# A change to a kernel

A Trainium2 kernel in raw Bass. Each change is traced through the code before it is run; then its result is given, and at the end why.

## The inputs

The reference program's inputs, by name, type and shape:

~~~text
L0_attn_X: float32 [2, 4096, 256]
L0_attn_W_in: float32 [1288, 256]
L0_attn_conv_w: float32 [768, 4]
L0_attn_conv_b: float32 [768]
L0_attn_dt_bias: float32 [8]
L0_attn_A_log: float32 [8]
L0_attn_D: float32 [8]
L0_attn_norm_w: float32 [512]
L0_attn_W_out: float32 [256, 512]
L0_ffn_gate_w: float32 [256, 64]
L0_ffn_shared_gate_w: float32 [256, 1]
L0_ffn_shared_gate_up_w: float32 [256, 1024]
L0_ffn_shared_down_w: float32 [512, 256]
L0_ffn_expert_gate_up_w: float32 [64, 256, 256]
L0_ffn_expert_down_w: float32 [64, 128, 256]
~~~

## The kernel

This version passes the check below. Parts that the changes do not touch are left out, as marked.

~~~python
import numpy as np
import concourse.bass as bass
from concourse import mybir
from concourse.alu_op_type import AluOpType as ALU
from contextlib import ExitStack
F32 = mybir.dt.float32
F32R = mybir.dt.float32r
BF16 = mybir.dt.bfloat16
U32 = mybir.dt.uint32
ACT = mybir.ActivationFunctionType
AX = mybir.AxisListType
P = 128
NB, LEN, DM = 2, 4096, 256
STEPS = LEN // P
TILES = NB * STEPS
TOK = NB * LEN
KD = DM // P
DI, NH, HD, NS = 512, 8, 64, 128
CONV = DI + 2 * NS
CT = CONV // P
TAPS = 4
HALO = TAPS - 1
KI = DI // P
ZA = DI // 2 - 5 * NH
EPS = 1e-5
NE, TOPK, CAP = 64, 8, 128
FI, FS = 128, 512
ROW = DM + NE
NEVER = -3.0e38
HALF = P // 2
SIDES = (slice(0, HALF), slice(HALF, P))
HEADS = NH // 2
BOUND, GRID, BURIED = 88.0, 12288.0, 32768.0
def is_number(j):
    return isinstance(j, int)
def plain(v):
    return v.bitcast(F32)
def follows(step):
    return not is_number(step) or step > 0
def build(nc, x_d, w_in_d, conv_w_d, conv_b_d, dt_bias_d, a_log_d, d_d, norm_w_d, w_out_d,
          gate_d, sgate_d, sgu_d, sdown_d, egu_d, edown_d, out_d):
    tokens_d = nc.dram_tensor("token_table", (TOK + CAP, ROW), F32, kind="Internal").ap()
    routed_d = nc.dram_tensor("routed_sum", (TOK + CAP, DM), F32, kind="Internal").ap()
    counts_d = nc.dram_tensor("count_table", ((TILES + 1) * NE, P), F32, kind="Internal").ap()
    shared_d = nc.dram_tensor("shared_rows", (STEPS // 4, P, NB * DM), F32, kind="Internal").ap()
    xnt_d = nc.dram_tensor("normed_transposed", (STEPS, P, KD * NB * P), F32, kind="Internal").ap()
    ctx = ExitStack()
    with ctx:
        def sb(name, shape, dt=F32):
            return ctx.enter_context(nc.sbuf_tensor(name, shape, dt))
        phase = []
        def sem(name):
            if not phase:
                phase.append(ExitStack())
            phase.append(phase[0].enter_context(nc.semaphore(name)))
            return phase[-1]
        def end_phase():
            numbers = sorted(s.num for s in phase[1:])
            starts = [n for n in numbers if n - 1 not in numbers]
            with nc.Block() as block:
                @block.sync
                def _(eng):
                    for n in starts:
                        end = n
                        while end in numbers:
                            end += 1
                        eng.sem_clear(range(n, end))
            phase.pop(0).close()
            phase.clear()
        def sems(name, n=2):
            return [sem(f"{name}{k}") for k in range(n)]
        x_all = sb("x_all", [P, NB, STEPS, DM])
        counts = sb("counts", [P, P])
        ends = sb("ends", [P, STEPS])
# ... lines 75 to 84 left out
        bank = [ctx.enter_context(nc.psum_tensor(f"bank{k}", [P, 512], F32)) for k in range(6)]
        bank_s = ctx.enter_context(nc.psum_tensor("bank_s", [P, 2, 512], F32))
        bank += [bank_s[:, k, :] for k in range(2)]
        memory = ExitStack()
        arena = [memory.enter_context(nc.sbuf_tensor("mamba_arena", [P, 17700], F32)), 0]
        def view(*shape):
            n = int(np.prod(shape))
            v = arena[0][:, arena[1]:arena[1] + n]
            arena[1] += n
            assert arena[1] <= arena[0].shape[1], arena[1]
            names = "abcd"[:len(shape)]
            if len(shape) > 1:
                v = v.rearrange(f"p ({' '.join(names)}) -> p {' '.join(names)}",
                                **{k: s for k, s in zip(names[1:], shape[1:])})
            return v
# ... lines 100 to 142 left out
        chosen = memory.enter_context(nc.sbuf_tensor("chosen", [P, NB, NE], BF16))
        def part(name, *shape):
            return memory.enter_context(nc.sbuf_tensor(name, [P, *shape], F32R))
        E_IN = 2 * DI + 2 * NS + NH
# ... lines 147 to 150 left out
        head_of = memory.enter_context(nc.sbuf_tensor("head_of", [P, HEADS], F32))
        run_t = memory.enter_context(nc.sbuf_tensor("run_t", [P, P], F32))
        run_parts = memory.enter_context(nc.sbuf_tensor("run_parts", [P, 4 * NB, 2, 2, HEADS], F32))
        row_kind = memory.enter_context(nc.sbuf_tensor("row_kind", [P, 2], F32))
        row_bank = memory.enter_context(nc.sbuf_tensor("row_bank", [P, 2, 2], F32))
        minus_fixed = memory.enter_context(nc.sbuf_tensor("minus_fixed", [P, 1], F32))
        a_all = memory.enter_context(nc.sbuf_tensor("a_all", [P, 6 * NH], F32))
        steps_a = a_all[:, 0:4 * NH].rearrange("p (m k j) -> p k m j", m=2 * NB, k=2)
        sp["a"] = a_all[:, 4 * NH:6 * NH].rearrange("p (b h) -> p b h", b=NB)
        wsgu_raw = x_all[:, 0, STEPS // 2:STEPS // 2 + KD * 2 * FS // DM, :].rearrange("p (k a) d -> p k (a d)", k=KD)
        wsdown_raw = x_all[:, 0, STEPS // 2 + KD * 2 * FS // DM:STEPS // 2 + KD * 2 * FS // DM + FS // P, :]
        scratch = arena[0][:, setup_start + KD * E_IN:]
        pair_of, row_pair, eights = scratch[:, 0:P], scratch[:, P:P + 1], scratch[:, P + 1:P + 17]
        fours = scratch[:, P + 17:P + 25]
        w_in_raw = arena[0][:, setup_start:setup_start + KD * E_IN].rearrange("p (k e) -> p k e", k=KD)
        zeros = memory.enter_context(nc.sbuf_tensor("zeros", [P, ROW], F32))
# ... lines 167 to 173 left out
        W_PIECES = (slice(DI + NH, DI + NH + 2 * P), slice(0, ZA + NH), slice(DI + NH + 2 * P, E_IN), slice(ZA + NH, DI + NH))
        def of_step(t, j):
            if is_number(j):
                return t[:, :, j]
            if len(t.shape) == 3:
                return t[:, :, bass.ds(j, 1)].rearrange("p b o -> p (b o)")
            return t[:, :, bass.ds(j, 1), :].rearrange("p b o d -> p b (o d)")
# ... lines 181 to 283 left out
        def by_quarter(v):
            return v.rearrange("p b (q j) -> p (b q) j", q=2)
        DEPTH_1, AHEAD = 5, 3
        def real(j):
            return not is_number(j) or 0 <= j < STEPS
        def shared_piece(gate_up, down, c):
            return gate_up[:, c // 2, (c % 2) * FS:(c % 2 + 1) * FS] if c < 4 else down[:, 2 * (c - 4):2 * (c - 4) + 2, :].rearrange("p k d -> p (k d)")
        def draining(i):
            return is_number(i) and i >= STEPS
        def flat(v):
            return v.rearrange("p h d -> p (h d)")
        def per_head(v):
            return v.unsqueeze(2).broadcast_to([P, NH, HD])
        def pipeline(eng, iteration):
            for i in range(DEPTH_1 + 2):
                iteration(i)
            with eng.Fori(DEPTH_1 + 2, STEPS - AHEAD) as i:
                iteration(i)
            for i in range(STEPS - AHEAD, STEPS + DEPTH_1):
                iteration(i)
        with nc.Block() as block:
            @block.sync
            def _(eng):
                def load(j):
                    eng.dma_start(of_step(x_all, j),
                                  x_d[:, bass.ds(j * P, P), :].rearrange("b p d -> p b d")).then_inc(x_loaded, 16)
                load(0)
                for piece, loaded in zip(W_PIECES, s_raw):
                    eng.dma_start(w_in_raw[:, :, piece], w_in_d.rearrange("(k p) e -> p k e", p=P)[:, :, piece]).then_inc(loaded, 16)
                eng.dma_start(conv_w, conv_w_d).then_inc(s_taps, 16)
                eng.dma_start(conv_b, conv_b_d.rearrange("p (c one) -> p c one", one=1)).then_inc(s_taps, 16)
                for b in range(NB):
                    eng.dma_start(a_neg[:, b, :], a_log_d.partition_broadcast(P)).then_inc(s_dt, 16)
                    eng.dma_start(dt_bias[:, b, :], dt_bias_d.partition_broadcast(P)).then_inc(s_dt, 16)
                for j in range(1, AHEAD):
                    eng.wait_ge(x_loaded, 16 * j)
                    load(j)
                eng.dma_start(w_out, w_out_d.rearrange("(k p) m -> p k m", p=P)).then_inc(s_late, 16)
                eng.dma_start(norm_w, norm_w_d.rearrange("p (k one) -> p k one", one=1)).then_inc(s_late, 16)
                eng.dma_start(d_skip, d_d.partition_broadcast(P)).then_inc(s_late, 16)
                eng.dma_start(w_gate[:, :, 0:NE], gate_d.rearrange("(k p) e -> p k e", p=P)).then_inc(s_late, 16)
                eng.dma_start(w_sgate, sgate_d).then_inc(s_late, 16)
                eng.wait_ge(x_loaded, 16 * AHEAD)
                eng.dma_start(wsgu_raw, sgu_d.rearrange("(k p) f -> p k f", p=P)).then_inc(wsgu_loaded, 16)
                eng.dma_start(wsdown_raw, sdown_d.rearrange("(k p) f -> p k f", p=P)).then_inc(wsdown_loaded, 16)
                eng.wait_ge(s_zero, 1)
                rows = (TOK + CAP) // P
                eng.dma_start(routed_d.rearrange("(p a) d -> p a d", p=P),
                              zeros[:, 0:DM].unsqueeze(1).broadcast_to([P, rows, DM])).then_inc(tables_zeroed, 16)
                eng.dma_start(tokens_d[TOK:TOK + CAP, :], zeros[:, :]).then_inc(tables_zeroed, 16)
                def iteration(i):
                    j0, j3, j4 = i, i - 3, i - 4
                    if real(i + AHEAD):
                        load(i + AHEAD)
                        eng.wait_ge(x_loaded, 16 * i + (16 * AHEAD + 16))
                        eng.nop(nofuse=True)
                    if real(j4):
                        eng.wait_ge(x2t_ready, j4 + 1)
                        eng.nop(nofuse=True)
                        eng.dma_start(xnt_d[bass.ds(j4, 1), :, :].rearrange("o p f -> (o p) f"), x2t.rearrange("p k b t -> p (k b t)")).then_inc(stored_xnt, 16)
                    if real(j3):
                        eng.wait_ge(x2_normed, j3 + 1)
                        eng.nop(nofuse=True)
                        for b in range(NB):
                            eng.dma_start(tokens_d[bass.ds(j3 * P + b * LEN, P), 0:DM], x2_norm[:, b, :]).then_inc(stored_rows, 16)
                    if real(j4):
                        eng.wait_ge(weights_ready, j4 + 1)
                        eng.nop(nofuse=True)
                        for b in range(NB):
                            eng.dma_start(tokens_d[bass.ds(j4 * P + b * LEN, P), DM:ROW], weights[:, b, :]).then_inc(stored_weights, 16)
                    if real(j4):
                        eng.wait_ge(counts_ready, j4 + 1)
                        eng.nop(nofuse=True)
                        for b in range(NB):
                            eng.dma_start(counts_d[bass.ds(j4 * NE + b * STEPS * NE, NE), :], counts[b * NE:(b + 1) * NE, :]).then_inc(counts_stored, 16)
                pipeline(eng, iteration)
                eng.wait_ge(counts_stored, 32 * STEPS)
                eng.wait_ge(tables_zeroed, 32)
                eng.wait_ge(stored_rows, 32 * STEPS)
                eng.wait_ge(stored_xnt, 16 * STEPS)
                eng.wait_ge(stored_weights, 32 * STEPS)
            @block.tensor
            def _(eng):
                def transpose(out, in_):
                    return nc.tensor.transpose(out, in_, identity[:, :])
                def terms(x, w):
                    return [(n, k, x[i], w[j]) for n, (k, i, j) in
                            enumerate((k, i, j) for k in range(KD) for i, j in ((0, 0), (0, 1), (1, 0)))]
                xnt, w_in, LAST = (xnt_hi, xnt_lo), (w_in_hi, w_in_lo), 3 * KD - 1
                def iteration(i):
                    j0, j1, j2, j3, j4 = i, i - 1, i - 2, i - 3, i - 4
# ... lines 375 to 417 left out
                    if real(j0):
# ... lines 419 to 421 left out
                        for n, k, x, w in terms(xnt, w_in):
                            last = nc.tensor.matmul(bank[2][:, 0:NB * (HALO + P)], w[:, k, DI + NH + 1 * P:DI + NH + 2 * P], x[:, k].rearrange("p b t -> p (b t)"),
                                                    start=n == 0, stop=n == LAST)
                        last.then_inc(projected1, 1)
                    if real(j0):
                        if real(j0 - 4):
                            eng.wait_ge(logit_ready, j0 - 3)
                        for n, k, x, w in terms(xnt, w_in):
                            last = nc.tensor.matmul(bank[4][:, 0:NB * (HALO + P)], w[:, k, DI + NH + 0 * P:DI + NH + 1 * P], x[:, k].rearrange("p b t -> p (b t)"),
                                                    start=n == 0, stop=n == LAST)
                        last.then_inc(projected0, 1)
                    if real(j0):
# ... lines 434 to 437 left out
                        for b in range(NB):
                            for n, k, x, w in terms(xnt, w_in):
                                last = nc.tensor.matmul(bank[1][:, b * (ZA + NH):(b + 1) * (ZA + NH)], x[:, k, b, HALO:], w[:, k, 0:ZA + NH], start=n == 0, stop=n == LAST)
                        last.then_inc(z_projected0, 1)
                    if real(j0):
                        if is_number(i) and i == 0:
                            eng.wait_ge(s_low, 3)
                        for n, k, x, w in terms(xnt, w_in):
                            last = nc.tensor.matmul(bank[5][:, 0:NB * (HALO + P)], w[:, k, DI + NH + 3 * P:DI + NH + 4 * P], x[:, k].rearrange("p b t -> p (b t)"),
                                                    start=n == 0, stop=n == LAST)
                        last.then_inc(projected3, 1)
                    if real(j0):
                        if real(j0 - 1):
                            eng.wait_ge(mix_ready1, j0)
                        for n, k, x, w in terms(xnt, w_in):
                            last = nc.tensor.matmul(bank[6][:, 0:NB * (HALO + P)], w[:, k, DI + NH + 2 * P:DI + NH + 3 * P], x[:, k].rearrange("p b t -> p (b t)"),
                                                    start=n == 0, stop=n == LAST)
                        last.then_inc(projected2, 1)
                    if real(j0):
                        for n, k, x, w in terms(xnt, w_in):
                            last = nc.tensor.matmul(bank[3][:, 0:NB * (HALO + P)], w[:, k, DI + NH + 4 * P:DI + NH + 5 * P], x[:, k].rearrange("p b t -> p (b t)"),
                                                    start=n == 0, stop=n == LAST)
                        last.then_inc(projected4, 1)
                    if real(j0):
                        for n, k, x, w in terms(xnt, w_in):
                            last = nc.tensor.matmul(bank[7][:, 0:NB * (HALO + P)], w[:, k, DI + NH + 5 * P:DI + NH + 6 * P], x[:, k].rearrange("p b t -> p (b t)"),
                                                    start=n == 0, stop=n == LAST)
                        last.then_inc(projected5, 1)
                    if real(j1):
# ... lines 467 to 492 left out
                    if real(j0):
# ... lines 494 to 497 left out
                        for n, k, x, w in terms(xnt, w_in):
                            last = nc.tensor.matmul(bank[0][:, 0:DI - ZA], x[:, k, 0, HALO:], w[:, k, ZA + NH:DI + NH], start=n == 0, stop=n == LAST)
                        last.then_inc(z_projected1, 1)
                    if real(j0):
# ... lines 502 to 526 left out
                    if real(j0):
                        if is_number(j0) and real(j0):
                            eng.wait_ge(conv_ready1, j0 + 1)
                        for n, k, x, w in terms(xnt, w_in):
                            last = nc.tensor.matmul(bank[6][:, 0:DI - ZA], x[:, k, 1, HALO:], w[:, k, ZA + NH:DI + NH], start=n == 0, stop=n == LAST)
                        last.then_inc(z_projected2, 1)
                    if real(j4):
# ... lines 534 to 581 left out
            def _(eng):
                def copy(out, in_):
                    return nc.scalar.activation(out, in_, ACT.Copy)
                def normalise(out, x, shift, scale):
                    for b in range(NB):
                        last = nc.scalar.activation(out[:, b, :], x[b], ACT.Identity, bias=shift[:, b:b + 1], scale=scale[:, b:b + 1])
                    return last
                def iteration(i):
# ... lines 590 to 601 left out
                    if real(j0):
                        eng.wait_ge(x_shift, j0 + 1)
                        x_now = of_step(x_all, j0)
                        normalise(x_norm, [x_now[:, b, :] for b in range(NB)], shift_x, rs_x).then_inc(x_normed, 1)
                    if is_number(i) and i == 0:
                        eng.wait_ge(s_raw[0], 16)
# ... lines 608 to 611 left out
                    if real(j3):
                        if real(j3 - 1):
                            eng.wait_ge(stored_rows, 32 * j3)
                        eng.wait_ge(x2_shift, j3 + 1)
                        x_now = of_step(x_all, j3)
                        normalise(x2_norm, [x_now[:, b, :] for b in range(NB)], shift_2, rs_2).then_inc(x2_normed, 1)
                    if real(j4):
                        if is_number(j4) and real(j4):
# ... lines 620 to 645 left out
                    if is_number(i) and 0 < i < 6:
                        if i == 1:
                            eng.wait_ge(wsgu_loaded, 16)
                            eng.wait_ge(wsdown_loaded, 16)
                        for c in (i - 1,) if i < 5 else (i - 1, i):
                            copy(shared_piece(wsgu_hi, wsdown_hi, c), shared_piece(wsgu_raw, wsdown_raw, c)).then_inc(shared_high, 1)
                    if is_number(i) and i == 0:
# ... lines 653 to 741 left out
                    if real(j4) and not draining(i):
                        nc.scalar.activation(of_step(shared_tanh, j4), logit[:, :, NE], ACT.Tanh, scale=0.5)
                    if real(j4) and draining(i):
                        copy(of_step(shared_tanh, j4), logit[:, :, NE]).then_inc(gates_kept, 1)
                pipeline(eng, iteration)
                nc.scalar.preload_act_table_set("silu_and_others")
# ... lines 748 to 751 left out
            def _(eng):
                def tt(out, a, b, op):
                    return nc.vector.tensor_tensor(out, a, b, op)
# ... lines 755 to 757 left out
                def iteration(i):
                    j0, j1, j2, j3, j4, j5 = i, i - 1, i - 2, i - 3, i - 4, i - 5
                    if real(j0):
                        eng.wait_ge(x_loaded, 16 * j0 + 16)
                        x_now = of_step(x_all, j0)
                        for b in range(NB):
                            last = nc.vector.bn_stats(st_x[:, b, :], x_now[:, b, :])
                        last.then_inc(x_stats, 1)
                    if real(j0):
# ... lines 767 to 1021 left out
                    if real(j2):
                        eng.wait_ge(x2_ready, j2 + 1)
                        x_now = of_step(x_all, j2)
                        for b in range(NB):
                            last = nc.vector.bn_stats(st_2[:, b, :], x_now[:, b, :])
                        last.then_inc(x2_stats, 1)
                    if real(j2):
# ... lines 1029 to 1046 left out
            def _(eng):
                def tt(out, a, b, op):
                    return nc.gpsimd.tensor_tensor(out, a, b, op)
# ... lines 1050 to 1062 left out
                def iteration(i):
# ... lines 1064 to 1093 left out
                    if is_number(i) and 1 < i < 7:
                        for c in (i - 2,) if i < 6 else (i - 2, i - 1):
                            eng.wait_ge(shared_high, c + 1)
                            tt(shared_piece(wsgu_lo, wsdown_lo, c), shared_piece(wsgu_raw, wsdown_raw, c),
# ... lines 1098 to 1136 left out
                    if real(j2):
                        eng.wait_ge(o_applied, j2 + 1)
                        x_now = of_step(x_all, j2)
                        tt(x_now, x_now, o_norm, ALU.add).then_inc(x2_ready, 1)
                    if real(j0):
                        if real(j0 - 1):
# ... lines 1143 to 1204 left out
        later_shared = view(NB, DM)
        f_sums = [view(4, NB, DM) for _ in range(2)]
        fst, fmv = view(2, 4, NB, 6), view(2, 4, NB, 2)
        fve, frs, fshift = view(2, 4, NB), view(2, 4, NB), view(2, 4, NB)
# ... lines 1209 to 1212 left out
        act_hi, act_lo = ([sb(f"act_{part}{v}", [P, FS // P, NB * P], F32R) for v in range(2)] for part in ("hi", "lo"))
        f_sums.append(act_s[:, :, :, :].rearrange("p v c t -> p (v c t)").rearrange("p (s b d) -> p s b d", s=4, b=NB))
        row_of = sb("row_of", [P, NE], U32)
        row_now = sb("row_now", [P, 2 * 2], U32)
# ... lines 1217 to 1234 left out
        silu_e_ready0, silu_e_ready1 = sem("silu_e_ready0"), sem("silu_e_ready1")
        act_e_ready0, act_e_ready1 = sem("act_e_ready0"), sem("act_e_ready1")
        down_e_done0, down_e_done1 = sem("down_e_done0"), sem("down_e_done1")
        out_e_ready0, out_e_ready1 = sem("out_e_ready0"), sem("out_e_ready1")
        added00, added01, added10, added11 = sem("added00"), sem("added01"), sem("added10"), sem("added11")
        xt_loaded = sem("xt_loaded")
        xt_high = sem("xt_high")
        xt_split = sem("xt_split")
        gate_ready = sem("gate_ready")
        up_done0, up_done1, up_done2, up_done3 = sem("up_done0"), sem("up_done1"), sem("up_done2"), sem("up_done3")
        silu_ready0, silu_ready1, silu_ready2, silu_ready3 = sem("silu_ready0"), sem("silu_ready1"), sem("silu_ready2"), sem("silu_ready3")
        act_ready0, act_ready1, act_ready2, act_ready3 = sem("act_ready0"), sem("act_ready1"), sem("act_ready2"), sem("act_ready3")
        act_high0, act_high1, act_high2, act_high3 = sem("act_high0"), sem("act_high1"), sem("act_high2"), sem("act_high3")
        act_split0 = sem("act_split0")
        down_done1 = sem("down_done1")
        shared_ready = sem("shared_ready")
        routed_loaded0, routed_loaded1, routed_loaded2, routed_loaded3 = sem("routed_loaded0"), sem("routed_loaded1"), sem("routed_loaded2"), sem("routed_loaded3")
        later_loaded = sem("later_loaded")
        f_added0, f_added1, f_added2, f_added3 = sem("f_added0"), sem("f_added1"), sem("f_added2"), sem("f_added3")
        f_stats0, f_stats1, f_stats2, f_stats3 = sem("f_stats0"), sem("f_stats1"), sem("f_stats2"), sem("f_stats3")
        f_mean, f_var, f_scale, f_shift = sem("f_mean"), sem("f_var"), sem("f_scale"), sem("f_shift")
        f_normed0, f_normed1, f_normed2, f_normed3 = sem("f_normed0"), sem("f_normed1"), sem("f_normed2"), sem("f_normed3")
        f_ready0, f_ready1, f_ready2, f_ready3 = sem("f_ready0"), sem("f_ready1"), sem("f_ready2"), sem("f_ready3")
        out_stored0, out_stored1, out_stored2, out_stored3 = sem("out_stored0"), sem("out_stored1"), sem("out_stored2"), sem("out_stored3")
        m_xt_loaded = sem("m_xt_loaded")
        m_xt_high = sem("m_xt_high")
        m_xt_split = sem("m_xt_split")
        m_shared_ready = sem("m_shared_ready")
        later_stored = sem("later_stored")
        m_gate_ready = sem("m_gate_ready")
        m_up_done0, m_up_done1, m_up_done2, m_up_done3 = sem("m_up_done0"), sem("m_up_done1"), sem("m_up_done2"), sem("m_up_done3")
        m_silu_ready0, m_silu_ready1, m_silu_ready2, m_silu_ready3 = sem("m_silu_ready0"), sem("m_silu_ready1"), sem("m_silu_ready2"), sem("m_silu_ready3")
        m_act_ready0, m_act_ready1, m_act_ready2, m_act_ready3 = sem("m_act_ready0"), sem("m_act_ready1"), sem("m_act_ready2"), sem("m_act_ready3")
        m_act_high0, m_act_high1, m_act_high2, m_act_high3 = sem("m_act_high0"), sem("m_act_high1"), sem("m_act_high2"), sem("m_act_high3")
        m_act_split3 = sem("m_act_split3")
        m_act_low0, m_act_low1, m_act_low2 = sem("m_act_low0"), sem("m_act_low1"), sem("m_act_low2")
        last_gates_ready = sem("last_gates_ready")
        m_down_done1 = sem("m_down_done1")
        counts_v = counts_d.rearrange("(i e) t -> e i t", e=NE)
        out_rows = out_d.rearrange("b l d -> (b l) d")
        carry_bank, chunk_bank, spread_bank = bank[4][:, 0:1], bank[5][:, 0:NE], bank[5][:, P:P + NE]
        LEAD = 3
        def real(j, steps):
            return not is_number(j) or 0 <= j < steps
        def halves(eng, iteration):
            for d in range(2):
                for odd in range(2):
                    iteration(2 * d + odd, odd, d)
            with eng.Fori(2, 8) as d:
                for odd in range(2):
                    iteration(2 * d + odd, odd, d)
            for odd in range(2):
                iteration(16 + odd, odd, 8)
        def tile_of(t, b, j):
            return t[:, b, j, :] if is_number(j) else t[:, b, bass.ds(j, 1), :].rearrange("p o d -> p (o d)")
        def tokens_of(d, g):
            return d.rearrange("(b l) d -> b l d", b=NB)[:, bass.ds(g * P, P), :].rearrange("b p d -> p b d")
        with nc.Block() as block:
            @block.sync
            def _(eng):
                eng.wait_ge(iotas, 3)
                eng.dma_start(counts_v[:, TILES, :], past_end[0:NE, :]).then_inc(tables_out, 16)
                def iteration_r1(i, odd, d):
                    j0, j1 = i, i - 1
                    if real(j1, 16):
                        eng.nop(nofuse=True)
                        eng.dma_start(wdown[:, 0, 1, :], edown_d[bass.ds(4 * j1 + 1, 1), :, :].rearrange("o p f -> (o p) f")).then_inc(wdown_loaded01, 16)
                    if real(j0, 16):
                        if real(j0 - 1, 16):
                            eng.wait_ge(xt_split, j0)
                        eng.nop(nofuse=True)
                        eng.dma_start(xt[:, 0].rearrange("p k t -> p (k t)"), xnt_d[bass.ds(j0, 1), :, :].rearrange("o p f -> (o p) f")).then_inc(xt_loaded, 16)
                    if not odd and real(d, 8):
                        if real(d - 1, 8):
                            eng.wait_ge(m_xt_split, d)
                        eng.nop(nofuse=True)
                        eng.dma_start(xt[:, 1].rearrange("p k t -> p (k t)"), xnt_d[bass.ds(d + 16, 1), :, :].rearrange("o p f -> (o p) f")).then_inc(m_xt_loaded, 16)
                    if real(j1, 16):
# ... lines 1313 to 1345 left out
                def load_tile(t):
                    eng.dma_start(xt[:, t % 2].rearrange("p k t -> p (k t)"), xnt_d[24 + t, :, :]).then_inc((xt_loaded, m_xt_loaded)[t % 2], 16)
                def load_sums(k, step, loaded):
                    eng.dma_start(routed[:, k], tokens_of(routed_d[0:TOK, :], step)).then_inc(loaded, 16)
                def store(step, stored):
                    eng.dma_start(tokens_of(out_rows, step), x_all[:, :, step, :]).then_inc(stored, 16)
                def load_later(n):
                    eng.dma_start(later_shared.rearrange("p b d -> p (b d)"), shared_d[n, :, :]).then_inc(later_loaded, 16)
# ... lines 1354 to 1358 left out
                eng.wait_ge(added11, 256)
                load_sums(1, 0, routed_loaded1)
                load_sums(3, 1, routed_loaded3)
                load_sums(0, 24, routed_loaded0)
                eng.wait_ge(later_stored, 128)
                load_later(0)
                load_sums(2, 16, routed_loaded2)
                for n in range(9):
                    if n < 7:
                        eng.wait_ge(f_added1, n + 1)
                        load_sums(1, 2 * n + 2, routed_loaded1)
                        eng.wait_ge(f_added3, n + 1)
                        load_sums(3, 2 * n + 3, routed_loaded3)
                        if n + LEAD + 2 < 8:
                            eng.wait_ge(m_xt_split, n + LEAD + 9)
                            load_tile(n + LEAD + 2)
                        eng.wait_ge(f_added0, n + 1)
                        load_sums(0, n + 25, routed_loaded0)
                        eng.wait_ge(f_added2, n + 1)
                        load_later(n + 1)
                        load_sums(2, n + 17, routed_loaded2)
                    for m in (n - 2,) if n < 8 else (n - 2, n - 1):
                        if m < 0:
                            continue
                        eng.wait_ge(f_ready1, m + 1)
                        store(2 * m, out_stored1)
                        eng.wait_ge(f_ready3, m + 1)
                        store(2 * m + 1, out_stored3)
                        eng.wait_ge(f_ready2, m + 1)
                        store(m + 16, out_stored2)
                        eng.wait_ge(f_ready0, m + 1)
                        store(m + 24, out_stored0)
                for stored in (out_stored0, out_stored1, out_stored2, out_stored3):
                    eng.wait_ge(stored, 16 * (STEPS // 4))
            @block.tensor
            def _(eng):
                def transpose(out, in_):
                    return nc.tensor.transpose(out, in_, identity[:, :])
                def up_shared(out, c, v):
                    for f in range(2):
                        columns = slice(f * FS + c * P, f * FS + (c + 1) * P)
                        parts = [(w, x, k) for k in range(KD) for w, x in ((wsgu_hi, xt_hi[v]), (wsgu_hi, xt_lo[v]), (wsgu_lo, xt_hi[v]))]
                        for n, (w, x, k) in enumerate(parts):
                            last = nc.tensor.matmul(out[:, f * 256:(f + 1) * 256], w[:, k, columns], x[:, k, :],
                                                    start=n == 0, stop=n == len(parts) - 1)
                    return last
                def down_shared(out, b, v):
                    for c in range(FS // P):
                        for n, (x, w) in enumerate(((act_hi[v], wsdown_hi), (act_hi[v], wsdown_lo), (act_lo[v], wsdown_hi))):
                            last = nc.tensor.matmul(out[:, b * DM:(b + 1) * DM], x[:, c, b * P:(b + 1) * P], w[:, c, :],
                                                    start=c + n == 0, stop=c == FS // P - 1 and n == 2)
                    return last
                eng.wait_ge(carry_matrix, 1)
                nc.tensor.matmul(carry_bank, carry_from, count_now[:, :], start=True, stop=True).then_inc(carry_moved, 1)
                nc.tensor.matmul(spread_bank, ones[0:NE, :], carry_spread[0:NE, :], start=True, stop=True)
                for i in range(STEPS):
                    if i in (0, STEPS // 2):
                        eng.wait_ge(ends_compared, 1 if i == 0 else 2)
                    last = nc.tensor.matmul(chunk_bank, ends_before[:, i, :], fold, start=i == 0, stop=i == STEPS - 1)
                last.then_inc(chunks_counted, 1)
# ... lines 1419 to 1508 left out
                OUT = (0, 5, 6, 7)
# ... lines 1510 to 1535 left out
            def _(eng):
                def copy(out, in_):
                    return nc.scalar.activation(out, in_, ACT.Copy)
# ... lines 1539 to 1639 left out
                def split_tile(t):
                    eng.wait_ge((xt_loaded, m_xt_loaded)[t % 2], (272, 144)[t % 2] + 16 * (t // 2))
                    copy(xt_hi[t % 2][:, :, :], xt[:, t % 2]).then_inc(m_xt_high, 1)
                split_tile(0)
                for n in range(-LEAD, 9):
# ... lines 1645 to 1660 left out
                    if 0 < n:
                        v = (n - 1) % 2
                        f_now = f_sums[(n - 1) % 3]
                        eng.wait_ge(f_shift, n)
                        for b in range(NB):
                            last = nc.scalar.activation(f_now[:, 1, b, :], f_now[:, 1, b, :], ACT.Identity, bias=fshift[:, v, 1, b:b + 1], scale=frs[:, v, 1, b:b + 1])
                        last.then_inc(f_normed1, 1)
                    if 0 < n:
                        v = (n - 1) % 2
                        for b in range(NB):
                            last = nc.scalar.activation(f_now[:, 3, b, :], f_now[:, 3, b, :], ACT.Identity, bias=fshift[:, v, 3, b:b + 1], scale=frs[:, v, 3, b:b + 1])
                        last.then_inc(f_normed3, 1)
                    if t < 8:
                        eng.wait_ge(m_up_done3, t + 9)
# ... lines 1675 to 1677 left out
                    if 0 < n:
                        v = (n - 1) % 2
                        for b in range(NB):
                            last = nc.scalar.activation(f_now[:, 2, b, :], f_now[:, 2, b, :], ACT.Identity, bias=fshift[:, v, 2, b:b + 1], scale=frs[:, v, 2, b:b + 1])
                        last.then_inc(f_normed2, 1)
                    if 0 < n:
                        v = (n - 1) % 2
                        for b in range(NB):
                            last = nc.scalar.activation(f_now[:, 0, b, :], f_now[:, 0, b, :], ACT.Identity, bias=fshift[:, v, 0, b:b + 1], scale=frs[:, v, 0, b:b + 1])
                        last.then_inc(f_normed0, 1)
                    if t < 8:
                        eng.wait_ge(m_act_ready3, t + 9)
                        copy(act_hi[t % 2][:, 3], bank[4][:, NB * P:2 * NB * P]).then_inc(m_act_high3, 1)
            @block.vector
            def _(eng):
# ... lines 1693 to 1724 left out
                def iteration_r1(i, odd, d):
# ... lines 1726 to 1755 left out
                    if odd and real(d, 8):
# ... lines 1757 to 1761 left out
                        nc.vector.tensor_tensor(act_lo[1][:, 2], act_s[:, 1, 2], plain(act_hi[1][:, 2]), ALU.subtract)
                        nc.vector.tensor_scalar(gate_s[:, 1, :], of_step(shared_tanh, d + 16), 1.0, 0.5, ALU.add, ALU.mult).then_inc(m_gate_ready, 1)
                    if real(j0, 16):
                        eng.wait_ge(xt_high, j0 + 1)
# ... lines 1766 to 1818 left out
                    if real(j1, 16):
                        nc.vector.tensor_scalar(gate_s[:, 0, :], of_step(shared_tanh, j1), 1.0, 0.5, ALU.add, ALU.mult).then_inc(gate_ready, 1)
                    if odd and real(d, 8):
                        eng.wait_ge(m_act_high3, d + 1)
# ... lines 1823 to 1835 left out
                OUT = (0, 5, 6, 7)
                def split_tile(t):
                    eng.wait_ge(m_xt_high, t + 9)
                    nc.vector.tensor_tensor(xt_lo[t % 2][:, :, :], xt[:, t % 2], plain(xt_hi[t % 2][:, :, :]), ALU.subtract).then_inc(m_xt_split, 1)
                split_tile(0)
                for n in range(-LEAD, 8):
                    t, v, f_now = n + LEAD, n % 2, f_sums[n % 3]
                    if t + 1 < 8:
                        split_tile(t + 1)
                    if 0 <= n < 8:
# ... lines 1846 to 1848 left out
                        if n > 2:
                            eng.wait_ge(f_ready0, n - 2)
                        for b in range(NB):
                            last = nc.vector.scalar_tensor_tensor(f_now[:, 0, b, :], bank[OUT[n % 4]][:, b * DM:(b + 1) * DM], shared_tanh[:, b, 24 + n:25 + n],
                                                                  routed[:, 0, b, :], ALU.mult, ALU.add)
                        last.then_inc(f_added0, 1)
                        if n >= 8 - LEAD:
                            eng.wait_ge(routed_loaded1, 16 * n + 16)
                            if n > 2:
                                eng.wait_ge(f_ready1, n - 2)
                            nc.vector.tensor_tensor(f_now[:, 1], routed[:, 1], shared[:, :, 2 * n, :], ALU.add).then_inc(f_added1, 1)
                        eng.wait_ge(f_added1, n + 1)
                        for b in range(NB):
                            last = nc.vector.bn_stats(fst[:, v, 1, b, :], f_now[:, 1, b, :])
                        last.then_inc(f_stats1, 1)
                    if t < 8:
# ... lines 1865 to 1868 left out
                    if 0 <= n < 8:
                        eng.wait_ge(f_added0, n + 1)
                        for b in range(NB):
                            last = nc.vector.bn_stats(fst[:, v, 0, b, :], f_now[:, 0, b, :])
                        last.then_inc(f_stats0, 1)
                    if 0 <= n < 8:
                        if n >= 8 - LEAD:
                            eng.wait_ge(routed_loaded3, 16 * n + 16)
                            if n > 2:
                                eng.wait_ge(f_ready3, n - 2)
                            nc.vector.tensor_tensor(f_now[:, 3], routed[:, 3], shared[:, :, 2 * n + 1, :], ALU.add).then_inc(f_added3, 1)
                        eng.wait_ge(f_added3, n + 1)
                        for b in range(NB):
                            last = nc.vector.bn_stats(fst[:, v, 3, b, :], f_now[:, 3, b, :])
                        last.then_inc(f_stats3, 1)
                    if t < 8:
# ... lines 1885 to 1888 left out
                    if 0 <= n < 8:
                        eng.wait_ge(routed_loaded2, 16 * n + 16)
                        eng.wait_ge(later_loaded, 16 * n + 16)
                        if n > 2:
                            eng.wait_ge(f_ready2, n - 2)
                        nc.vector.tensor_tensor(f_now[:, 2], routed[:, 2], later_shared, ALU.add).then_inc(f_added2, 1)
                        if n > 1:
                            eng.wait_ge(f_shift, n - 1)
# ... lines 1897 to 1909 left out
                        eng.wait_ge(m_silu_ready3, t + 9)
                        nc.vector.tensor_tensor(bank[4][:, NB * P:2 * NB * P], bank[4][:, NB * P:2 * NB * P], silu_s[:, t % 2, 3], ALU.mult).then_inc(m_act_ready3, 1)
                    if 0 <= n < 8:
                        eng.wait_ge(f_added2, n + 1)
                        for b in range(NB):
                            last = nc.vector.bn_stats(fst[:, v, 2, b, :], f_now[:, 2, b, :])
                        last.then_inc(f_stats2, 1)
                        eng.wait_ge(f_stats0, n + 1)
                        eng.nop(nofuse=True)
                        for b in range(NB):
                            last = nc.vector.bn_aggr(fmv[:, v, 0, b, :], fst[:, v, 0, b, :])
                        last
                    if t < 8:
                        eng.wait_ge(m_act_high2, t + 9)
                        nc.vector.tensor_tensor(act_lo[t % 2][:, 2], bank[3][:, NB * P:2 * NB * P], plain(act_hi[t % 2][:, 2]), ALU.subtract).then_inc(m_act_low2, 1)
                    if 0 <= n < 8:
                        eng.wait_ge(f_stats2, n + 1)
                        eng.nop(nofuse=True)
                        for b in range(NB):
                            last = nc.vector.bn_aggr(fmv[:, v, 2, b, :], fst[:, v, 2, b, :])
                        last.then_inc(f_mean, 1)
                    if t < 8:
                        eng.wait_ge(m_act_high3, t + 9)
                        nc.vector.tensor_tensor(act_lo[t % 2][:, 3], bank[4][:, NB * P:2 * NB * P], plain(act_hi[t % 2][:, 3]), ALU.subtract).then_inc(m_act_split3, 1)
            @block.gpsimd
            def _(eng):
                nc.gpsimd.iota(past_end, pattern=[[1, P]], base=1, channel_multiplier=0,
                               allow_small_or_imprecise_dtypes=True).then_inc(iotas, 1)
                nc.gpsimd.iota(slot, pattern=[[1, 1]], base=0, channel_multiplier=1,
                               allow_small_or_imprecise_dtypes=True).then_inc(iotas, 1)
                nc.gpsimd.iota(expert, pattern=[[1, NE]], base=0, channel_multiplier=0,
                               allow_small_or_imprecise_dtypes=True).then_inc(iotas, 1)
                def iteration_r1(i, odd, d):
                    j0, j1, j2 = i, i - 1, i - 2
                    if real(j2, 16):
                        eng.wait_ge(added01, 16 * j2 + 16)
                        eng.wait_ge(out_e_ready1, j2 + 1)
                        eng.nop(nofuse=True)
                        nc.gpsimd.indirect_dma_start(routed_d[:, :], bass.IndirectOffsetOnAxis(scatter_now[:, 1, 0:1], 0),
                                                     out_e[:, 1, 0, :], None, compute_op=ALU.add).then_inc(added10, 16)
                    if real(j0, 16):
                        if is_number(j0) and j0 == 0:
                            eng.wait_ge(tables_out, 16)
                        eng.wait_ge(row_now_ready, j0 + 1)
                        eng.nop(nofuse=True)
                        nc.gpsimd.indirect_dma_start(slot_counts[:, 0, 0, :], None, counts_d[:, :],
                                                     bass.IndirectOffsetOnAxis(row_now[:, 0:1], 0)).then_inc(counts_gathered00, 16)
                    if real(j0, 16):
                        eng.nop(nofuse=True)
# ... lines 1959 to 2001 left out
                        eng.nop(nofuse=True)
                        nc.gpsimd.indirect_dma_start(rows[:, 1, 1, :], None, tokens_d[:, :],
                                                     bass.IndirectOffsetOnAxis(gather_now[:, 1, 1:2], 0)).then_inc(rows_gathered11, 16)
                halves(eng, iteration_r1)
                def stored_sums(n):
                    f_next = f_sums[n % 3]
                    eng.wait_ge(routed_loaded1, 16 * n + 16)
                    if n > 2:
                        eng.wait_ge(f_ready1, n - 2)
                    nc.gpsimd.tensor_tensor(f_next[:, 1], routed[:, 1], shared[:, :, 2 * n, :], ALU.add).then_inc(f_added1, 1)
                    eng.wait_ge(routed_loaded3, 16 * n + 16)
                    if n > 2:
                        eng.wait_ge(f_ready3, n - 2)
                    nc.gpsimd.tensor_tensor(f_next[:, 3], routed[:, 3], shared[:, :, 2 * n + 1, :], ALU.add).then_inc(f_added3, 1)
                def scale_and_shift(n):
                    v = n % 2
                    eng.wait_ge(f_mean, n + 1)
                    eng.nop(nofuse=True)
                    nc.gpsimd.tensor_scalar(fve[:, v], fmv[:, v, :, :, 1], EPS, None, ALU.add).then_inc(f_var, 1)
                    nc.gpsimd.tensor_scalar(fshift[:, v], fmv[:, v, :, :, 0], -1.0, None, ALU.mult).then_inc(f_var, 1)
                    eng.wait_ge(f_var, 2 * n + 2)
                    nc.gpsimd.tensor_tensor(frs[:, v], fve[:, v], minus_half[:, :].unsqueeze(1).broadcast_to([P, 4, NB]), ALU.pow).then_inc(f_scale, 1)
                    eng.wait_ge(f_scale, n + 1)
                    nc.gpsimd.tensor_tensor(fshift[:, v], fshift[:, v], frs[:, v], ALU.mult).then_inc(f_shift, 1)
                def add_residual(n):
                    f_now = f_sums[n % 3]
                    for k, step, normed, ready in ((1, 2 * n, f_normed1, f_ready1), (3, 2 * n + 1, f_normed3, f_ready3),
                                                   (2, n + 16, f_normed2, f_ready2), (0, n + 24, f_normed0, f_ready0)):
                        eng.wait_ge(normed, n + 1)
                        x_now = of_step(x_all, step)
                        nc.gpsimd.tensor_tensor(x_now, x_now, f_now[:, k], ALU.add).then_inc(ready, 1)
                stored_sums(0)
                stored_sums(1)
                for n in range(9):
                    if n < 8:
                        scale_and_shift(n)
                    if n > 0:
                        add_residual(n - 1)
                    if n + 2 < 8 - LEAD:
                        stored_sums(n + 2)
        end_phase()
def kernel(**inputs):
    import concourse.bacc as bacc
    from concourse.bass_utils import run_bass_kernel_spmd
    a = {k: np.asarray(v) for k, v in inputs.items()}
    def by_partition(v):
        return np.moveaxis(v.reshape(-1, P, *v.shape[1:]), 1, 0)
    w = a["L0_attn_W_in"]
    w_in = np.concatenate([w[0:ZA], w[2 * DI + 2 * NS:], w[ZA:DI], w[DI:2 * DI + 2 * NS]])
    laid = {
        "x": a["L0_attn_X"], "w_in": w_in.T, "conv_w": by_partition(a["L0_attn_conv_w"]), "conv_b": by_partition(a["L0_attn_conv_b"]),
        "dt_bias": a["L0_attn_dt_bias"], "a_log": a["L0_attn_A_log"], "d": a["L0_attn_D"], "norm_w": by_partition(a["L0_attn_norm_w"]),
        "w_out": a["L0_attn_W_out"].T, "gate": a["L0_ffn_gate_w"], "sgate": by_partition(a["L0_ffn_shared_gate_w"][:, 0]),
        "sgu": a["L0_ffn_shared_gate_up_w"], "sdown": a["L0_ffn_shared_down_w"],
        "egu": a["L0_ffn_expert_gate_up_w"], "edown": a["L0_ffn_expert_down_w"],
    }
    laid = {f"in_{k}": np.ascontiguousarray(v) for k, v in laid.items()}
    nc = bacc.Bacc("TRN2", target_bir_lowering=False, num_devices=1)
    args = [nc.dram_tensor(k, v.shape, mybir.dt.from_np(v.dtype), kind="ExternalInput").ap() for k, v in laid.items()]
    out = nc.dram_tensor("out_0", (NB, LEN, DM), F32, kind="ExternalOutput").ap()
    build(nc, *args, out)
    r = run_bass_kernel_spmd(nc, [laid], core_ids=[0])
    return r.results[0]["out_0"]
~~~

## The check

Each version is built for the chip and then run in the instruction-level simulator with its race detector on. The run must end, and the outputs must be finite and agree with the reference within bounds. A version can fail by a data race, a semaphore race, a deadlock, NaN or inf, wrong values, a read of memory that it has not written, or a refusal by the build. The simulator fills memory that was never written with NaN and refuses most reads of bytes that still belong to an earlier tile. The race detector takes semaphore waits and drains, with what follows from them, as order. Queue order serves between TensorE's matmuls and transposes, except in the row-tile case below; on another engine it does not order a compute instruction's write after an earlier compute instruction's read, whatever the distance. It also counts as data races, when nothing orders them, two engines on one PSUM bank and 32-partition quadrant, reads included; two matmuls from different row tiles of one tiling mode into one bank and quadrant; and two Pool instructions in which different Q7 cores both read or both write the same 16 partitions, the cores being counted from each operand's start partition. A wait on an engine's compute instruction covers its earlier compute instructions. Most reads of SBUF or PSUM bytes last written under another tensor's name are refused, padding included.

## Change 1, to the kernel above

~~~diff
--- before.py
+++ after.py
@@ -1256,7 +1256,9 @@
         f_normed0, f_normed1, f_normed2, f_normed3 = sem("f_normed0"), sem("f_normed1"), sem("f_normed2"), sem("f_normed3")
         f_ready0, f_ready1, f_ready2, f_ready3 = sem("f_ready0"), sem("f_ready1"), sem("f_ready2"), sem("f_ready3")
         out_stored0, out_stored1, out_stored2, out_stored3 = sem("out_stored0"), sem("out_stored1"), sem("out_stored2"), sem("out_stored3")
+        f_last = sem("f_last")
         m_xt_loaded = sem("m_xt_loaded")
+        LAST = [(6, 1), (6, 3), (6, 2), (6, 0), (7, 3), (7, 0)]
         m_xt_high = sem("m_xt_high")
         m_xt_split = sem("m_xt_split")
         m_shared_ready = sem("m_shared_ready")
@@ -1285,6 +1287,10 @@
                     iteration(2 * d + odd, odd, d)
             for odd in range(2):
                 iteration(16 + odd, odd, 8)
+        def slots_of(n, slots):
+            all_slots = {1: (2 * n, f_normed1, f_ready1), 3: (2 * n + 1, f_normed3, f_ready3),
+                         2: (n + 16, f_normed2, f_ready2), 0: (n + 24, f_normed0, f_ready0)}
+            return [(k, *all_slots[k]) for k in slots]
         def tile_of(t, b, j):
             return t[:, b, j, :] if is_number(j) else t[:, b, bass.ds(j, 1), :].rearrange("p o d -> p (o d)")
         def tokens_of(d, g):
@@ -1380,13 +1386,25 @@
                     for m in (n - 2,) if n < 8 else (n - 2, n - 1):
                         if m < 0:
                             continue
-                        eng.wait_ge(f_ready1, m + 1)
+                        if (m, 1) in LAST:
+                            eng.wait_ge(f_last, LAST.index((m, 1)) + 1)
+                        else:
+                            eng.wait_ge(f_ready1, m + 1 - (m == 7))
                         store(2 * m, out_stored1)
-                        eng.wait_ge(f_ready3, m + 1)
+                        if (m, 3) in LAST:
+                            eng.wait_ge(f_last, LAST.index((m, 3)) + 1)
+                        else:
+                            eng.wait_ge(f_ready3, m + 1 - (m == 7))
                         store(2 * m + 1, out_stored3)
-                        eng.wait_ge(f_ready2, m + 1)
+                        if (m, 2) in LAST:
+                            eng.wait_ge(f_last, LAST.index((m, 2)) + 1)
+                        else:
+                            eng.wait_ge(f_ready2, m + 1 - (m == 7))
                         store(m + 16, out_stored2)
-                        eng.wait_ge(f_ready0, m + 1)
+                        if (m, 0) in LAST:
+                            eng.wait_ge(f_last, LAST.index((m, 0)) + 1)
+                        else:
+                            eng.wait_ge(f_ready0, m + 1 - (m == 7))
                         store(m + 24, out_stored0)
                 for stored in (out_stored0, out_stored1, out_stored2, out_stored3):
                     eng.wait_ge(stored, 16 * (STEPS // 4))
@@ -1931,6 +1949,12 @@
                     if t < 8:
                         eng.wait_ge(m_act_high3, t + 9)
                         nc.vector.tensor_tensor(act_lo[t % 2][:, 3], bank[4][:, NB * P:2 * NB * P], plain(act_hi[t % 2][:, 3]), ALU.subtract).then_inc(m_act_split3, 1)
+                for n, slots in ((6, (1, 3, 2, 0)), (7, (3, 0))):
+                    f_now = f_sums[n % 3]
+                    for k, step, normed, ready in slots_of(n, slots):
+                        eng.wait_ge(normed, n + 1)
+                        x_now = of_step(x_all, step)
+                        nc.vector.tensor_tensor(x_now, x_now, f_now[:, k], ALU.add).then_inc(f_last, 1)
             @block.gpsimd
             def _(eng):
                 nc.gpsimd.iota(past_end, pattern=[[1, P]], base=1, channel_multiplier=0,
@@ -2023,10 +2047,9 @@
                     nc.gpsimd.tensor_tensor(frs[:, v], fve[:, v], minus_half[:, :].unsqueeze(1).broadcast_to([P, 4, NB]), ALU.pow).then_inc(f_scale, 1)
                     eng.wait_ge(f_scale, n + 1)
                     nc.gpsimd.tensor_tensor(fshift[:, v], fshift[:, v], frs[:, v], ALU.mult).then_inc(f_shift, 1)
-                def add_residual(n):
+                def add_residual(n, slots=(1, 3, 2, 0)):
                     f_now = f_sums[n % 3]
-                    for k, step, normed, ready in ((1, 2 * n, f_normed1, f_ready1), (3, 2 * n + 1, f_normed3, f_ready3),
-                                                   (2, n + 16, f_normed2, f_ready2), (0, n + 24, f_normed0, f_ready0)):
+                    for k, step, normed, ready in slots_of(n, slots):
                         eng.wait_ge(normed, n + 1)
                         x_now = of_step(x_all, step)
                         nc.gpsimd.tensor_tensor(x_now, x_now, f_now[:, k], ALU.add).then_inc(ready, 1)
@@ -2035,10 +2058,11 @@
                 for n in range(9):
                     if n < 8:
                         scale_and_shift(n)
-                    if n > 0:
+                    if 0 < n < 7:
                         add_residual(n - 1)
                     if n + 2 < 8 - LEAD:
                         stored_sums(n + 2)
+                add_residual(7, (1, 2))
         end_phase()
 def kernel(**inputs):
     import concourse.bacc as bacc
~~~

### Trace

1. The diff, hunk by hunk.
 - Semaphores: `f_last = sem("f_last")` is added, and a Python list `LAST` of six (n, slot) pairs.
 - `slots_of(n, slots)`: returns step, `f_normed*` and `f_ready*` for chosen slots.
 - Sync stores: pairs in `LAST` wait on `f_last`, the others on `f_ready*` at `m + 1 - (m == 7)`.
 - Vector tail: six new in-place adds on `x_all` with `f_sums[0]` and `f_sums[1]`, each incrementing `f_last`.
 - GpSimd: `add_residual` takes slots, its loop guard becomes `0 < n < 7`, and `add_residual(7, (1, 2))` follows the loop.

2. Names. Does `LAST` clash with the tensor block's `LAST = 3 * KD - 1`? That one is assigned inside its own `_` function, so it is local there and its nested `iteration` closes over it. The new one belongs to `build`. `slots_of` reads `f_normed*` and `f_ready*` from `build`, all created before this phase's blocks are traced, and it is defined before both callers. `f_last` is made by `sem()` in the same phase, so `end_phase` clears it with the rest. The printed second-phase semaphores come to roughly 90; lines 1217 to 1234 are left out, so the total cannot be formed, but the growth is one.

3. Which adds run where? GpSimd, n=0: `scale_and_shift(0)` only. n=1: `add_residual(0)`. A middle trip, n=4: `add_residual(3)`. n=6: `add_residual(5)`. n=7: `scale_and_shift(7)` and no add. n=8: nothing. Then slots 1 and 2 of tile 7. Vector does tile 6 slots 1, 3, 2, 0 and tile 7 slots 3, 0. Together this is 6·4 + 2 + 6 = 32 adds, each (n, slot) once. Steps: Vector takes 12, 13, 22, 30, then 15 and 31; GpSimd takes 14 and 23 for tile 7. No step is missed or doubled.

4. Are the semaphore counts on the store side right? `f_ready1` gets six increments for tiles 0 to 5 and a seventh from tile 7, since tile 6 is skipped. Sync, m=0, waits 1; m=5 waits 6; m=6 is wholly in `LAST`; m=7 slot 1 waits `8 - 1 = 7`, met only by tile 7's add. `f_ready2` is identical. `f_ready3` and `f_ready0` end at 6, and m=7 does not wait on them, because (7, 3) and (7, 0) are in `LAST`. For `f_last`, m=6 waits 1, 2, 3, 4 in the order slots 1, 3, 2, 0, and m=7 waits 5 for slot 3 and 6 for slot 0. The Vector loop issues exactly in that order. Only Vector increments `f_last`, and a wait on an engine's compute instruction covers its earlier compute instructions, so no other increment can satisfy a value early.

5. Does another printed wait rely on the missing increments? Vector's `f_ready0` to `f_ready3` waits use `n - 2`, at most 5 for n=7, reached by `add_residual(4)` in GpSimd's n=5 trip. GpSimd's `stored_sums` runs only to n=4 and waits at most 2. Neither reaches 7 or 8. Some Scalar lines (1645 to 1660) and Vector lines are left out, so a wait there cannot be inspected.

6. Does dropping `add_residual(6)` from the n=7 trip remove an order that `scale_and_shift` used? `scale_and_shift(7)` overwrites `frs[:, 1]` and `fshift[:, 1]`, which Scalar reads while normalising tile 5. The printed order comes from `add_residual(5)` in the n=6 trip, which waits `f_normed1`, `f_normed3`, `f_normed2` and `f_normed0` at 6. That trip is still inside `0 < n < 7`, and it precedes `scale_and_shift(7)` on the queue. GpSimd's own earlier read of `frs[:, 1]` for tile 5 is also covered: its multiply increments `f_shift` to 6, Scalar waits on that before the tile 5 normalise, and those `f_normed` waits follow. There is no `scale_and_shift(8)`, so the removed n=7 waits protect nothing later of this kind.

7. Can `f_sums` be overwritten under a delayed read? Tile 6 uses `f_sums[0]` and tile 7 uses `f_sums[1]`. The next writers would be tiles 9 and 10, which do not exist, and tile 7's writes go to `f_sums[1]`. Tile 7's writes follow reads for tile 4 through `f_ready* >= 5`, still on GpSimd. Tile 6's writes into `f_sums[0]` follow tile 3 through value 4. `f_sums[2]`, which aliases `act_s`, is last read for tile 5 on GpSimd.

8. Is each new Vector read ordered after its writer? `f_now[:, k]` was last written by Scalar's two normalise activations, and the second of them carries `f_normed*`. The add waits `normed, n + 1`: 7 for tile 6 and 8 for tile 7. Scalar does tile 7 in its n=8 trip under `0 < n`, so 8 is reached. The Vector engine page of the Trainium skill warns that its pipeline flush does not make a same-engine read-after-write safe; here the six adds touch disjoint `x_all` steps, so none reads another's output.

9. Who owns `x_all` before the adds? It is written under its own name in the first phase, separated from this phase by the intervening block and `end_phase`. In the printed second-phase lines only residual adds and stores touch it. Each store waits for the add of its own step, so the DMA read is ordered after the write. GpSimd's concurrent adds for tile 7 write steps 14 and 23, disjoint from Vector's 12, 13, 15, 22, 30 and 31.

10. Are the operands legal? `of_step(x_all, step)` with an integer gives `[P, NB, DM]`, and `f_now[:, k]` has the same shape. Both are F32 in SBUF over 128 partitions from partition 0, so the start quadrants agree, and the hang condition of the Vector engine page, two inputs in different quadrants, is absent. Output equals input 0 exactly, so the overlap is elementwise. Port contention with GpSimd costs time only. No PSUM bank is touched.

11. Can the tail block? Vector reaches it after `f_mean` has become 8 from its n=7 trip. GpSimd then raises `f_shift` to 8, having needed only `add_residual(5)` before it. Scalar's tile 6 and 7 normalises depend on `f_shift` and on Vector work already done; they do not wait for `f_last` in any printed line. Sync sends the loads for tile 7 in its n=6 trip, before its m=4 stores, and its n=8 trip waits for `f_last` only after all loads. No cycle appears: Vector tail to Scalar to GpSimd `f_shift` to Vector `f_mean`, which is earlier in Vector's queue.

12. Weighing. The arithmetic is the same sum on another engine, so values should not change. The riskiest point is the wait chain before `scale_and_shift(7)`, closed by `add_residual(n - 1)` still running at n=6. The riskiest new access is Vector's read of `f_sums[1]` for tile 7, closed by `eng.wait_ge(normed, n + 1)`. No fault stands in the printed lines; the remainder is the unprinted lines. The forecast is a pass.

Verdict before the run: it passes the check (chance of passing: 91 in 100).

### Result

The version passed the check. It also gave the right result on a Trainium2 chip.

## Why change 1 passed

A near version failed with a semaphore race:

~~~text
SemaphoreRace: DVE (I-9227) increments semaphore 154:f_ready1 from 6 to 7 and is not ordered after SP (I-5984)'s wait for it >= 6, which can be met by Pool (I-9741) (incremented it to 6) and also by this update: on hardware the wait may pass after either.
~~~

From that version to this one:

~~~diff
--- before.py
+++ after.py
@@ -1257,5 +1257,7 @@
         f_ready0, f_ready1, f_ready2, f_ready3 = sem("f_ready0"), sem("f_ready1"), sem("f_ready2"), sem("f_ready3")
         out_stored0, out_stored1, out_stored2, out_stored3 = sem("out_stored0"), sem("out_stored1"), sem("out_stored2"), sem("out_stored3")
+        f_last = sem("f_last")
         m_xt_loaded = sem("m_xt_loaded")
+        LAST = [(6, 1), (6, 3), (6, 2), (6, 0), (7, 3), (7, 0)]
         m_xt_high = sem("m_xt_high")
         m_xt_split = sem("m_xt_split")
@@ -1385,11 +1387,23 @@
                         if m < 0:
                             continue
-                        eng.wait_ge(f_ready1, m + 1)
+                        if (m, 1) in LAST:
+                            eng.wait_ge(f_last, LAST.index((m, 1)) + 1)
+                        else:
+                            eng.wait_ge(f_ready1, m + 1 - (m == 7))
                         store(2 * m, out_stored1)
-                        eng.wait_ge(f_ready3, m + 1)
+                        if (m, 3) in LAST:
+                            eng.wait_ge(f_last, LAST.index((m, 3)) + 1)
+                        else:
+                            eng.wait_ge(f_ready3, m + 1 - (m == 7))
                         store(2 * m + 1, out_stored3)
-                        eng.wait_ge(f_ready2, m + 1)
+                        if (m, 2) in LAST:
+                            eng.wait_ge(f_last, LAST.index((m, 2)) + 1)
+                        else:
+                            eng.wait_ge(f_ready2, m + 1 - (m == 7))
                         store(m + 16, out_stored2)
-                        eng.wait_ge(f_ready0, m + 1)
+                        if (m, 0) in LAST:
+                            eng.wait_ge(f_last, LAST.index((m, 0)) + 1)
+                        else:
+                            eng.wait_ge(f_ready0, m + 1 - (m == 7))
                         store(m + 24, out_stored0)
                 for stored in (out_stored0, out_stored1, out_stored2, out_stored3):
@@ -1941,5 +1955,5 @@
                         eng.wait_ge(normed, n + 1)
                         x_now = of_step(x_all, step)
-                        nc.vector.tensor_tensor(x_now, x_now, f_now[:, k], ALU.add).then_inc(ready, 1)
+                        nc.vector.tensor_tensor(x_now, x_now, f_now[:, k], ALU.add).then_inc(f_last, 1)
             @block.gpsimd
             def _(eng):
~~~

The easiest thing to break was the meaning of the counts. The tile 6 and tile 7 adds are now split over two engines, while the store queue tells steps apart only by a number. What keeps it right is `.then_inc(f_last, 1)` on the Vector adds. Each `f_ready*` is then raised by GpSimd alone: `f_ready1` and `f_ready2` reach 7, `f_ready3` and `f_ready0` reach 6. `f_last` is raised by Vector alone, to 6, in the order of `LAST`.

The near version incremented `ready` there. For tile 6 its Vector add could take `f_ready1` "from 6 to 7" with nothing ordering it after the wait for 6. That wait guards the store of tile 5. The Vector add needs `f_normed1` at 7, which follows `scale_and_shift(6)`, and GpSimd issues that before `add_residual(5)`. So Vector's increment could stand in for GpSimd's sixth, and step 10 could be stored before its add.

The rule, from the check and the message, is that a wait must not be satisfiable by different unordered increments. The separate semaphore, with `m + 1 - (m == 7)` for the skipped tile, meets it.

The trace in hindsight. The forecast was right. Step 4 decided it: it counted each `f_ready*` with tile 6 skipped, found seven for slots 1 and 2 and six for slots 3 and 0, and said "Only Vector increments `f_last`", in the order the waits expect. Step 6 added that `add_residual(5)` still precedes `scale_and_shift(7)`. Step 3 slipped in one word: GpSimd's n=0 trip does not run `scale_and_shift(0)` only, since `n + 2 < 8 - LEAD` holds there and `stored_sums(2)` follows; its count of residual adds is unaffected. Steps 2 and 5 left open a semaphore total and waits in lines left out; steps 9 and 11 spoke only for printed lines. The pass in the simulator and the right result on the chip settle that the build accepts the total and that no left-out wait hangs.

To carry over. When part of a loop's work moves to another engine, check that each counted semaphore keeps one incrementing engine, or that each increment a wait does not count is ordered after that wait or after the increments it counts, and recount the waits for the trips taken out.
